# Six more wide slices with a rotated expert order, and a reordered tail: row copies, ranking, list building and the dynamic pair loop

A Trainium2 kernel in raw Bass, reviewed for correctness before it was run.

## The reference

~~~python
import numpy as np
import jax
import jax.numpy as jnp
def _softmax(x, axis=-1):
    return jax.nn.softmax(x, axis=axis)
def _gelu(x):
    return jax.nn.gelu(x, approximate=True)
def _silu(x):
    return jax.nn.silu(x)
def _sigmoid(x):
    return jax.nn.sigmoid(x)
def _layernorm(x, axis=-1, eps=1e-05):
    m = jnp.mean(x, axis=axis, keepdims=True)
    v = jnp.var(x, axis=axis, keepdims=True)
    return (x - m) / jnp.sqrt(v + eps)
def _scatter_add(tgt, idx, src, axis=0):
    return tgt.at[idx].add(src)
def _segment_sum(src, seg, n):
    return jax.ops.segment_sum(src, seg, n)
kernel_name = 'mk_adaln_ffn_d1_seqx_r4_4a0a41'
def setup_inputs(seed: int=0):
    np.random.seed(seed)
    _w = jnp.asarray
    def _rec_inputs():
        import jax
        import jax.numpy as jnp
        _rk = jax.random.key(seed)
        x = -7.109e-05 + 0.9999 * jax.random.normal(jax.random.fold_in(_rk, 1), (2, 1024, 256), jnp.float32)
        _lenS = 1024 - jax.random.randint(jax.random.fold_in(_rk, 7), (2,), 0, max(1, 1024 // 4) + 1, jnp.int32)
        _lenS2 = 1024 - jax.random.randint(jax.random.fold_in(_rk, 8), (2,), 0, max(1, 1024 // 4) + 1, jnp.int32)
        cond_1024 = 0.00191187 + 0.999416 * jax.random.normal(jax.random.fold_in(_rk, 11), (2, 256), jnp.float32)
        return (x, cond_1024)
    x, cond_1024 = _rec_inputs()
    def _L0_cond_setup():
        import jax, jax.numpy as jnp
        import numpy as np
        N, T, D, H = (64, 64, 256, 256)
        key = jax.random.key(seed)
        k1, k2, k3, k4 = jax.random.split(key, 4)
        x = jax.random.normal(k1, (N, T, D), dtype=jnp.float32)
        h0 = jax.random.normal(k2, (N, H), dtype=jnp.float32)
        Wx = jax.random.normal(k3, (D, H), dtype=jnp.float32) / jnp.sqrt(jnp.float32(D))
        Wh = jax.random.normal(k4, (H, H), dtype=jnp.float32) / jnp.sqrt(jnp.float32(H))
        b = jnp.zeros((H,), dtype=jnp.float32)
        return {'x': x, 'h0': h0, 'Wx': Wx, 'Wh': Wh, 'b': b}
    _L0_cond_all = _L0_cond_setup()
    _L0_cond_in = {k: v for k, v in _L0_cond_all.items() if k in ('Wx', 'Wh', 'b')}
    del _L0_cond_all
    def _L0_ffn_setup():
        import jax, jax.numpy as jnp
        import numpy as np
        B, S, H = (2, 512, 256)
        E, I, K = (8, 1024, 2)
        def _moe_forward(x, gate_w, wg, wu, wd):
            b, s, h = x.shape
            x_flat = x.reshape(-1, h)
            logits = x_flat @ gate_w.T
            top_v, top_i = jax.lax.top_k(logits, K)
            probs = jax.nn.softmax(top_v.astype(jnp.float32), axis=-1).astype(logits.dtype)
            one_hot = jax.nn.one_hot(top_i, E, dtype=probs.dtype)
            combine = jnp.einsum('tk,tke->et', probs, one_hot)
            def body(acc, ws):
                wge, wue, wde, we = ws
                hidden = jax.nn.silu(x_flat @ wge.T) * (x_flat @ wue.T)
                return (acc + we[:, None] * (hidden @ wde.T), None)
            out, _ = jax.lax.scan(body, jnp.zeros_like(x_flat), (wg, wu, wd, combine))
            return out.reshape(b, s, h)
        key = jax.random.key(seed)
        ks = jax.random.split(key, 5)
        scale_h = 1.0 / np.sqrt(H)
        scale_i = 1.0 / np.sqrt(I)
        x = jax.random.normal(ks[0], (B, S, H), dtype=jnp.float32)
        gate_w = jax.random.normal(ks[1], (E, H), dtype=jnp.float32) * scale_h
        wg = jax.random.normal(ks[2], (E, I, H), dtype=jnp.float32) * scale_h
        wu = jax.random.normal(ks[3], (E, I, H), dtype=jnp.float32) * scale_h
        wd = jax.random.normal(ks[4], (E, H, I), dtype=jnp.float32) * scale_i
        return {'x': x, 'gate_w': gate_w, 'wg': wg, 'wu': wu, 'wd': wd}
    _L0_ffn_all = _L0_ffn_setup()
    _L0_ffn_in = {k: v for k, v in _L0_ffn_all.items() if k in ('gate_w', 'wg', 'wu', 'wd')}
    del _L0_ffn_all
    return {'x': x, 'cond_1024': cond_1024, 'L0_cond_Wx': _L0_cond_in['Wx'], 'L0_cond_Wh': _L0_cond_in['Wh'], 'L0_cond_b': _L0_cond_in['b'], 'L0_ffn_gate_w': _L0_ffn_in['gate_w'], 'L0_ffn_wg': _L0_ffn_in['wg'], 'L0_ffn_wu': _L0_ffn_in['wu'], 'L0_ffn_wd': _L0_ffn_in['wd']}
def reference(x, cond_1024, L0_cond_Wx, L0_cond_Wh, L0_cond_b, L0_ffn_gate_w, L0_ffn_wg, L0_ffn_wu, L0_ffn_wd):
    import jax
    import jax.numpy as jnp
    def _L0_cond_ref(x, h0, Wx, Wh, b):
        import jax, jax.numpy as jnp
        import numpy as np
        N, T, D, H = (64, 64, 256, 256)
        xW = jnp.einsum('ntd,dh->nth', x, Wx) + b
        def step(prev_h, xw_t):
            next_h = jnp.tanh(xw_t + prev_h @ Wh)
            return (next_h, next_h)
        _, hs = jax.lax.scan(step, h0, jnp.swapaxes(xW, 0, 1))
        return jnp.swapaxes(hs, 0, 1)
    def _L0_ffn_ref(x, gate_w, wg, wu, wd):
        import jax, jax.numpy as jnp
        import numpy as np
        B, S, H = (2, 512, 256)
        E, I, K = (8, 1024, 2)
        def _moe_forward(x, gate_w, wg, wu, wd):
            b, s, h = x.shape
            x_flat = x.reshape(-1, h)
            logits = x_flat @ gate_w.T
            top_v, top_i = jax.lax.top_k(logits, K)
            probs = jax.nn.softmax(top_v.astype(jnp.float32), axis=-1).astype(logits.dtype)
            one_hot = jax.nn.one_hot(top_i, E, dtype=probs.dtype)
            combine = jnp.einsum('tk,tke->et', probs, one_hot)
            def body(acc, ws):
                wge, wue, wde, we = ws
                hidden = jax.nn.silu(x_flat @ wge.T) * (x_flat @ wue.T)
                return (acc + we[:, None] * (hidden @ wde.T), None)
            out, _ = jax.lax.scan(body, jnp.zeros_like(x_flat), (wg, wu, wd, combine))
            return out.reshape(b, s, h)
        return _moe_forward(x, gate_w, wg, wu, wd)
    x = x + _L0_ffn_ref(_L0_cond_ref(x, cond_1024, L0_cond_Wx, L0_cond_Wh, L0_cond_b), L0_ffn_gate_w, L0_ffn_wg, L0_ffn_wu, L0_ffn_wd)
    return x
_drawn_inputs = setup_inputs
def setup_inputs(seed=0):
    import zlib
    import numpy as np
    out = dict(_drawn_inputs(seed))
    spreads = {'L0_cond_b': (0.0, 0.1)}
    factors = {}
    for name, (base, spread) in spreads.items():
        noise = np.random.default_rng([zlib.crc32(name.encode()), seed]).standard_normal(out[name].shape)
        drawn = base * np.exp(spread * noise) if base else spread * noise
        out[name] = jnp.asarray(drawn.astype(out[name].dtype))
    for name, factor in factors.items():
        out[name] = (out[name] * factor).astype(out[name].dtype)
    return out
~~~

## The kernel before

This version passed the check below.

Parts that the change does not touch are left out, as marked.

~~~python
from contextlib import ExitStack
import concourse.bass as bass
from concourse import mybir
F32 = mybir.dt.float32
F16 = mybir.dt.float16
I32 = mybir.dt.int32
ALU = mybir.AluOpType
ACT = mybir.ActivationFunctionType
AX = mybir.AxisListType
P = 128
SCALE = 16.0
NEG = -3.0e38
PAD = 8
TURN_ROWS_AT = (3, 4)
TANH_AT, RANK_AT, X_HI_AT = 12, 14, 22
TICKS = 19
FIRST = 32
START, PERIOD, HALF_T = 208 + FIRST, 24, 12
R = 64
WIDE = 24
FRONT_AT = range(FIRST + 25, FIRST + 121, 12)
UNITS, FIRST_UNITS, FIRST_STEPS = 14, 24, 6
SILU_AT, HI_AT = (2, 8), (5, 11)
MUL_AT, LO_AT = (4, 10), (6, 0)
YT_AT, WEIGH_AT, X_OUT_AT = 12, (15, 18), (21, 22)
Y_TURN_AT, X_TURN_AT = (13, 14), (19, 20)
SLICE_AT, TAKE_AT, SHIFT_AT, PASS_AT = (7, 8, 9, 11), 19, (13, 14), 15
ADD_AT, SCATTER_AT = (16, 22), (0, 3, 6, 9)
EXTRA = 2
LAST_SCATTERS = (-10, -6, -4, -1)
def build(nc, xT, x, h0T, wx, wh, bias, gateT, w_all, tok0, out):
    B, T, D = x.shape
    H = wh.shape[0]
    E = gateT.shape[2]
    KC = H // P
    TOK = B * T
    STEPS = P // B
    N = T + FIRST
    NBLK = -(-N // STEPS)
    WCOL = w_all.shape[2]
    INNER = WCOL // (3 * KC)
    IC = INNER // P
    HC = IC // 2
    GU = KC * 2 * INNER
    QW = HC * R
    CHUNK = 512
    NCH = E * WCOL // CHUNK
    RING = 4
    REGION = TOK + P
    ROWP = H + PAD
    RT = 22
    NPAIR = (N - START) // PERIOD
    DYN = NPAIR + EXTRA
    J = E // 2
    W = 2 * TOK // R + J
    WL = W + 1
    BIG = 1.0e6
    SEEDS = -(-STEPS // 3) * 2 * B
# ... lines 59 to 61 left out
    rows_dram = nc.dram_tensor("expert_rows", (E * REGION, ROWP), F32, kind="Internal").ap()
# ... lines 63 to 66 left out
    def busy_act(n):
        p, o = pair_of(n)
        if p < -1 or (p == -1 and o not in X_OUT_AT):
            return False
        return o % HALF_T in SILU_AT + HI_AT or o in X_OUT_AT + WEIGH_AT + (YT_AT,)
    def rows_at(blk):
        return [tt for tt in range(5, STEPS) if not busy_act(blk * STEPS + tt)][:4]
    def late(blk):
        return max(1, rows_at(blk)[3] + 1 - RANK_AT)
    def first(blk):
        return 0 if blk else FIRST
    def x_hi_at(blk):
        if blk == 0:
            return FIRST + 3
        return [tt for tt in range(X_HI_AT, STEPS) if not busy_act(blk * STEPS + tt)][0]
    def scatter_steps(blk):
        n = blk * STEPS + TICKS + 1 + late(blk)
# ... lines 84 to 97 left out
    with ExitStack() as ctx:
        def sb(name, shape, dt):
            return ctx.enter_context(nc.sbuf_tensor(name, shape, dt))
        def ps(name, shape, dt):
            return ctx.enter_context(nc.psum_tensor(name, shape, dt))
        def sem(name):
            return ctx.enter_context(nc.semaphore(name))
# ... lines 105 to 236 left out
        s_row = sem("slice_rows_set")
        s_ls = sem("list_made")
        s_xrow = sem("pair_in")
        s_tk = sem("meta_taken")
        s_mv = sem("meta_passed_on")
        s_mt = sem("place_and_weight_set")
        s_xtp = sem("pair_turned")
        s_xt = sem("pair_T")
        s_g = sem("gate_done")
        s_u = sem("up_done")
        s_sil = sem("silu_done")
        s_hid = sem("hidden_done")
        s_hhi = sem("hT_hi_done")
        s_hlo = sem("hT_lo_done")
        s_d = sem("down_done")
        s_yt = sem("yT_copied")
        s_yb = sem("y_turned")
        s_y = sem("y_weighed")
        s_scat = sem("y_added")
        s_scat_last = sem("y_added_last")
        block = ctx.enter_context(nc.Block())
        def preact(n):
            blk, t = divmod(n, STEPS)
            c = blk % 2 * P + t // 3 * 2 * B
            return xw[n % 3][:, c:c + 2 * B]
        def fixed(v):
            return isinstance(v, int)
        def wide(p):
            return fixed(p) and p < WIDE
        def expert(p, half):
            return p % E if wide(p) else 2 * (p % (E // 2)) + half
        def parts(p):
            return p if wide(p) else 2 * p - WIDE
        LISTED, ENDS = 11, 8
        def end_of(eng, j):
            return eng.value_load(ends[0:1, j:j + 1], min_val=1 + j, max_val=W) + DYN
        def end_of_all(eng):
            eng.wait_ge(s_ls, ENDS)
            return end_of(eng, J - 1)
        def split_of(blk, tt):
            n = blk * STEPS + tt - 4 - FIRST
            return n if 0 <= n < 2 * NCH else None
        def half_stage(n):
            return stage[:, n // 2 % RING, (n % 2) * CHUNK // 2:(n % 2 + 1) * CHUNK // 2]
        @block.sync
        def _(sp):
            sp.dma_start(wx_sb, wx.rearrange("(k p) n -> p k n", p=P)).then_inc(s_wx, 16)
            sp.dma_start(xt, xT[:, :, 0:P]).then_inc(s_x, 16)
            sp.dma_start(b_sb[:], bias).then_inc(s_wx, 16)
            sp.dma_start(h0[:], h0T).then_inc(s_h0, 16)
            sp.dma_start(gate_sb, gateT).then_inc(s_gate, 16)
            sp.dma_start(tok[:], tok0).then_inc(s_gate, 16)
            def load_x(blk):
                sp.wait_ge(s_xlo, blk)
                sp.dma_start(xt, xT[:, :, blk * P:(blk + 1) * P]).then_inc(s_x, 16)
            def load_chunk(c):
                if c >= RING:
                    sp.wait_ge(s_cl, 2 * (c - RING + 1))
                sp.dma_start(stage[:, c % RING], w_cols[:, c * CHUNK:(c + 1) * CHUNK]).then_inc(s_st[c % RING], 16)
            def load_pair(p, groups):
                sp.wait_ge(s_sc, scattered(groups))
                sp.wait_ge(s_row, p + 1 if fixed(p) else set_count)
                if not fixed(p) or p > 0:
                    sp.wait_ge(s_xtp, 2 * p if fixed(p) else turned_count)
                    sp.wait_ge(s_tk, 3 * p if fixed(p) else taken_count)
# ... lines 302 to 310 left out
            for n in range(FIRST, N):
# ... lines 312 to 324 left out
                if o == SLICE_AT[1] and p >= -1:
                    if p == -1:
                        sp.wait_ge(s_fill, 16 * E)
                    load_pair(p + 1, counted(p + 1))
            for p in range(NPAIR + 1, DYN):
                load_pair(p, NBLK - 1)
            load_pair(DYN, NBLK)
            end = end_of_all(sp)
            set_count = sp.alloc_register("set_count")
            turned_count = sp.alloc_register("turned_count")
            taken_count = sp.alloc_register("taken_count")
            sp.reg_mov(set_count, DYN + 2)
            sp.reg_mov(turned_count, 2 * (DYN + 1))
            sp.reg_mov(taken_count, 3 * (DYN + 1))
            with sp.Fori(DYN + 1, end + 1) as p:
                load_pair(p, NBLK)
                sp.reg_add(set_count, set_count, 1)
# ... lines 342 to 345 left out
        def _(pe):
# ... lines 347 to 395 left out
            def ranks(i, g):
# ... lines 397 to 400 left out
                pe.matmul(p_cnt, all1[:], seen[:, 1 - i, :], start=False, stop=True,
                          skip_group_check=True).then_inc(s_rk, 1)
            def route(i, g, tt):
                blk = g + 1
                if tt == 0:
# ... lines 406 to 429 left out
            def gate_up(p, half, e, up, g, n0, n1):
# ... lines 431 to 441 left out
                for n in range(n0, n1):
# ... lines 443 to 445 left out
                    mm = pe.matmul(dst[:, at + c * cols:at + (c + 1) * cols], w[:, e, col:col + P],
                                   xs[:, xpart, 0:P] if wide(p) else xs[:, xpart, half * R:(half + 1) * R],
                                   start=(n % (3 * KC) == 0), stop=(n % (3 * KC) == 3 * KC - 1), skip_group_check=True)
                if n1 == each * 3 * KC:
                    mm.then_inc(s_u if up else s_g, 1)
            def down(p, half, e, g, n0, n1):
                q = 2 * p + half
                if n0 == 0:
                    if half == 0 and g == 0 and (not fixed(p) or p):
                        pe.wait_ge(s_yt, p)
                    pe.wait_ge(s_hlo, 2 * q + g + 1)
                cols, each = (P, HC // 2) if wide(p) else (R, HC)
                first = (2 * half + g) * each if wide(p) else g * each
                opens = g == 0 and (half == 0 or not wide(p))
                closes = g == 1 and (half == 1 or not wide(p))
                for n in range(n0, n1):
                    c, m = n // 6, n // 3 % 2
                    w, part = ((w_hi, hT_hi), (w_hi, hT_lo), (w_lo, hT_hi))[n % 3]
                    a = m * P if wide(p) else m * P + half * R
                    col = GU + (first + c) * H + m * P
                    mm = pe.matmul(p_yT[:, a:a + cols], w[:, e, col:col + P],
# ... lines 467 to 477 left out
            def tile(p, o, n):
# ... lines 479 to 484 left out
                if t < 0:
                    return 0
                if wide(t):
                    m0, m1 = n0 // 2, n1 // 2
                else:
# ... lines 490 to 501 left out
            def step(blk, i, tt):
# ... lines 503 to 505 left out
                pi, pt = (i, tt - 1) if tt else (1 - i, STEPS - 1)
                if not last and tt - first(blk) in (2, 3, 4):
                    pe.wait_ge(s_clr, 3 * blk + tt - first(blk) + 2)
                if n + 1 < N:
# ... lines 510 to 519 left out
                if p >= 0:
                    units += tile(p, o, n)
                if not last:
                    units += next_xw(blk, tt)
                if blk:
                    units += route(1 - i, blk - 1, tt)
                if p >= 1 and o in Y_TURN_AT:
                    turn_y(p - 1, Y_TURN_AT.index(o))
# ... lines 528 to 539 left out
            for n in range(15):
                pe.matmul(bank[(3, 4, 6)[n % 3]][:].rearrange("p (a c) -> p a c", a=4), all1[:],
                          all1[:].unsqueeze(1).to_broadcast([P, 4, P]), start=True, stop=True, skip_group_check=True)
            pe.wait_ge(s_whi, 1)
            pe.wait_ge(s_prep, 2)
            pe.wait_ge(s_xlo, 1)
            pe.wait_ge(s_clr, 3)
            for r in range(3):
                for n in range(12):
                    mm = xw_mm(0, r, n)
            mm.then_inc(s_xw, 1)
            pe.wait_ge(s_whi, 2)
            pe.wait_ge(s_prep, 3)
            pe.wait_ge(s_cp, 5)
            hi_products(FIRST)
            for n in range(FIRST, N):
                step(n // STEPS, n // STEPS % 2, n % STEPS)
            ALL = HC * 6
            def finish_pair(p, e):
                for g in range(2):
                    down(p, 1, e, g, 0, ALL)
            def both(p, half, e, g):
                for up in range(2):
                    gate_up(p, half, e, up, g, 0, ALL)
            def whole_pair(p, j, between=None):
                ea, eb = 2 * j, 2 * j + 1
                both(p, 0, ea, 0)
                for m in range(2):
                    turn_y(p - 1, m)
                both(p, 0, ea, 1)
                if between is not None:
                    between()
                both(p, 1, eb, 0)
                both(p, 1, eb, 1)
                for g in range(2):
                    down(p, 0, ea, g, 0, ALL)
                for part in range(2):
                    turn_x(p + 1, part)
                finish_pair(p, eb)
            g = NBLK - 1
            pe.wait_ge(s_hi, T + 1)
            pe.wait_ge(s_lo, T + 1)
            logits(g % 2, g)
            finish_pair(NPAIR - 1, expert(NPAIR - 1, 1))
            for part in range(2):
                turn_rows(g % 2, g, part)
            whole_pair(NPAIR, NPAIR % J, lambda: ranks(g % 2, g))
            to = []
            def load_ends():
                pe.wait_ge(s_ls, ENDS)
                to.extend(end_of(pe, j) for j in range(J))
            for p in range(NPAIR + 1, DYN):
                whole_pair(p, p % J, load_ends if p == DYN - 1 else None)
            for j in range(J):
                with pe.Fori(to[j - 1] if j else DYN, to[j]) as p:
                    whole_pair(p, j)
            for m in range(2):
                turn_y(to[J - 1] - 1, m)
        @block.scalar
        def _(act):
            def copy_rows(g, n):
                act.wait_ge(s_tr, g * 2 + 2)
                if n == 0 and g > 0:
                    act.wait_ge(s_sc, scattered(g))
                cols = slice((n % 2) * H, (n % 2 + 1) * H)
                act.copy(rows16[:, n // 2, cols], p_rows[:, cols]).then_inc(s_rows, 1)
            def tanh_weight(g):
                act.wait_ge(s_rt, g * RT + 10)
                act.activation(st[:, 6:7], st[:, 5:6], ACT.Tanh, scale=0.5 / SCALE).then_inc(s_tanh, 1)
            def x_out(p, part):
                act.wait_ge(s_xtp, 2 * p + 2)
                if not fixed(p):
                    act.wait_ge(s_u, 4 * p)
                elif p > 1:
                    act.wait_ge(s_u, 4 * p - 4)
                xs = x_Tb if fixed(p) and p < DYN and p % 2 else x_Ta
                act.copy(xs[:, KC * part:KC * (part + 1), :].rearrange("p c t -> p (c t)"),
                         p_x[:, KC * part * P:KC * (part + 1) * P]).then_inc(s_xt, 1)
            def silu(p, half, g):
                q = 2 * p + half
                act.wait_ge(s_g, 2 * q + g + 1)
                if not fixed(q) or q:
                    act.wait_ge(s_hlo, 2 * q + g - 1)
                act.activation(hid[:, g * QW:(g + 1) * QW], p_g[:, g * QW:(g + 1) * QW],
                               ACT.Silu, scale=1 / SCALE).then_inc(s_sil, 1)
            def hidden_hi(p, half, g):
                q = 2 * p + half
                act.wait_ge(s_hid, 2 * q + g + 1)
                if not fixed(q) or q > 1:
                    act.wait_ge(s_d, 2 * q + g - 3)
                act.copy(hT_hi[half][:, g * QW:(g + 1) * QW], hid[:, g * QW:(g + 1) * QW]).then_inc(s_hhi, 1)
            def copy_yT(p):
                act.wait_ge(s_d, 4 * p + 4)
                if not fixed(p) or p:
                    act.wait_ge(s_yb, p)
                act.copy(yT, p_yT[:, 0:2 * P]).then_inc(s_yt, 1)
            def weigh(p, half):
# ... lines 637 to 639 left out
                act.wait_ge(s_mt, 2 * parts(p) + 2 * half + 2)
                part = slice(0, P) if wide(p) else slice(half * R, (half + 1) * R)
                act.activation(y_sb[part, :], p_y[part, :], ACT.Copy,
                               scale=weight_now[part, 0:1]).then_inc(s_y, 1)
# ... lines 644 to 652 left out
            def step(blk, i, tt):
# ... lines 654 to 660 left out
                if p >= 0:
# ... lines 662 to 668 left out
                    if p >= 1 and o == YT_AT:
                        copy_yT(p - 1)
                    if p >= 1 and o in WEIGH_AT and (o == WEIGH_AT[0] or not wide(p - 1)):
                        weigh(p - 1, WEIGH_AT.index(o))
                if p >= -1 and o in X_OUT_AT:
                    x_out(p + 1, X_OUT_AT.index(o))
                if blk:
                    if tt in rows_at(blk):
                        copy_rows(blk - 1, rows_at(blk).index(tt))
                    if tt == TANH_AT:
                        tanh_weight(blk - 1)
                if blk < NBLK - 1 and tt == x_hi_at(blk):
                    act.wait_ge(s_x, 16 * (blk + 2))
                    act.wait_ge(s_xw, blk + 1)
                    act.copy(x_hi, xt).then_inc(s_xhi, 1)
                if split_of(blk, tt) is not None:
                    split(split_of(blk, tt))
            act.dma_start(wh_sb, wh.rearrange("(k p) n -> p k n", p=P)).then_inc(s_wh, 16)
            act.wait_ge(s_c, 1)
            act.activation(st[:, 7:8], all1[:, 0:1], ACT.Silu)
            act.wait_ge(s_wx, 32)
            act.activation(wx_hi, wx_sb, ACT.Copy, scale=SCALE).then_inc(s_whi, 1)
            act.wait_ge(s_x, 16)
            act.copy(x_hi, xt).then_inc(s_xhi, 1)
            act.wait_ge(s_wh, 16)
            act.activation(wh_hi[:], wh_sb, ACT.Copy, scale=SCALE).then_inc(s_whi, 1)
            act.wait_ge(s_h0, 16)
            act.copy(hi[:, 0, :, R - B:R], h0[:]).then_inc(s_hi, 1)
            hi_of(FIRST)
            for n in range(FIRST, N):
                step(n // STEPS, n // STEPS % 2, n % STEPS)
            def whole_pair(p, between=None):
                silu(p, 0, 0)
                if between is not None:
                    between()
                hidden_hi(p, 0, 0)
                silu(p, 0, 1)
                weigh(p - 1, 0)
                hidden_hi(p, 0, 1)
                silu(p, 1, 0)
                weigh(p - 1, 1)
                hidden_hi(p, 1, 0)
                silu(p, 1, 1)
                hidden_hi(p, 1, 1)
                for part in range(2):
                    x_out(p + 1, part)
                copy_yT(p)
            g = NBLK - 1
            copy_yT(NPAIR - 1)
            for n in range(4):
                copy_rows(g, n)
            whole_pair(NPAIR, lambda: tanh_weight(g))
            for p in range(NPAIR + 1, DYN):
                whole_pair(p)
            end = end_of_all(act)
            with act.Fori(DYN, end) as p:
                whole_pair(p)
            for half in range(2):
                weigh(end - 1, half)
        @block.vector
        def _(v):
            def present(g):
                return here[:, 0:1] if g == 0 else here[:, 1:2] if g == NBLK - 1 else None
            def route(i, g, tick):
                def done(k):
                    v.wait_ge(s_rt, g * RT + k)
                def op(o):
                    o.then_inc(s_rt, 1)
                if tick == 1:
                    v.wait_ge(s_lg, g + 1)
                    op(v.tensor_copy(lg[:], p_lg))
                if tick == 3:
                    done(1)
                    op(v.tensor_reduce(st[:, 0:1], lg[:], AX.X, ALU.max))
                if tick == 4:
                    done(2)
                    op(v.scalar_tensor_tensor(out=pick[:], in0=lg[:], scalar=st[:, 0:1], in1=rev[:],
                                              op0=ALU.is_equal, op1=ALU.mult))
                if tick == 5:
                    done(3)
                    op(v.tensor_reduce(st[:, 4:5], pick[:], AX.X, ALU.max))
                if tick == 6:
                    done(4)
                    op(v.tensor_scalar(oh1[:], rev[:], st[:, 4:5], None, ALU.is_equal))
                if tick == 7:
                    done(5)
                    op(v.scalar_tensor_tensor(out=lg2[:], in0=oh1[:], scalar=NEG, in1=lg[:],
                                              op0=ALU.mult, op1=ALU.add))
                if tick == 8:
                    done(6)
                    op(v.tensor_reduce(st[:, 1:2], lg2[:], AX.X, ALU.max))
                if tick == 9:
                    done(7)
                    op(v.scalar_tensor_tensor(out=pick[:], in0=lg2[:], scalar=st[:, 1:2], in1=rev[:],
                                              op0=ALU.is_equal, op1=ALU.mult))
                if tick == 10:
                    done(8)
                    op(v.tensor_reduce(st[:, 4:5], pick[:], AX.X, ALU.max))
                    op(v.tensor_tensor(st[:, 5:6], st[:, 0:1], st[:, 1:2], ALU.subtract))
                if tick == 11:
                    done(10)
                    if present(g) is None:
                        op(v.tensor_scalar(oh2[:], rev[:], st[:, 4:5], None, ALU.is_equal))
                    else:
                        op(v.tensor_scalar(oh2[:], rev[:], st[:, 4:5], present(g), ALU.is_equal, ALU.mult))
                if tick == 12:
                    done(11)
                    if present(g) is None:
                        op(v.tensor_tensor(chosen[:], oh1[:], oh2[:], ALU.add))
                    else:
                        op(v.scalar_tensor_tensor(out=chosen[:], in0=oh1[:], scalar=present(g), in1=oh2[:],
                                                  op0=ALU.mult, op1=ALU.add))
                if tick == 13:
                    done(12)
                    op(v.tensor_tensor(seen[:, 1 - i, :], seen[:, i, :], chosen[:], ALU.add))
                if tick == 15:
                    v.wait_ge(s_rk, g + 1)
                    done(13)
                    op(v.tensor_tensor(rank[:], p_rank, base[:], ALU.add))
                if tick == 16:
                    done(14)
                    op(v.tensor_tensor_reduce(pick[:], oh1[:], rank[:], 1.0, 0.0, ALU.mult, ALU.add, st[:, 2:3]))
                if tick == 17:
                    done(15)
                    op(v.tensor_tensor_reduce(pick[:], oh2[:], rank[:], 1.0, 0.0, ALU.mult, ALU.add, st[:, 3:4]))
# ... lines 794 to 796 left out
                    op(v.tensor_scalar(meta[:, 0, 1:2], st[:, 6:7], 0.5 / SCALE, 0.5 / SCALE, ALU.mult, ALU.add))
                if tick == 18:
                    op(v.tensor_scalar(meta[:, 1, 1:2], st[:, 6:7], -0.5 / SCALE, 0.5 / SCALE, ALU.mult, ALU.add))
                    op(v.tensor_copy(meta[:, :, 0:1], tok[:].unsqueeze(1).to_broadcast([P, 2, 1])))
                if tick == 19:
                    done(19)
                    op(v.tensor_scalar(tok[:], tok[:], float(STEPS), None, ALU.add))
# ... lines 804 to 809 left out
            def make_slice(p, k, es=None):
                if es is None:
                    es = slice(expert(p, 0), expert(p, 1) + 1)
                begin, limit = taken[:, es], have[:, es]
                if wide(p):
                    begin, limit = begin.to_broadcast([P, 2]), limit.to_broadcast([P, 2])
                if k == 0:
                    if not fixed(p) or p:
                        v.wait_ge(s_xrow, 32 * p)
                        v.wait_ge(s_sl, 5 * p)
                        v.wait_ge(s_tk, 3 * p)
                    if fixed(p):
                        v.wait_ge(s_cnt, NBLK if p == DYN else NBLK - 1 if p > NPAIR else counted(p))
                    v.scalar_tensor_tensor(out=upto2[:], in0=begin, scalar=float(P if wide(p) else R), in1=limit,
                                           op0=ALU.add, op1=ALU.min).then_inc(s_sl, 1)
                elif k == 1:
                    v.wait_ge(s_sl, 5 * p + 1)
                    if wide(p):
                        v.tensor_tensor(row_now[:], upto2[0:1, :], row_off[:], ALU.add).then_inc(s_row, 1)
                    else:
                        v.tensor_scalar(row_now[:], upto2[0:1, :], -float(R), None, ALU.add).then_inc(s_row, 1)
                    v.tensor_tensor(pos2[:], upto2[:], in_wide[:] if wide(p) else in_half[:], ALU.add).then_inc(s_sl, 1)
                elif k == 2:
                    v.wait_ge(s_sl, 5 * p + 2)
                    v.tensor_tensor(val2[:], pos2[:], begin, ALU.is_ge).then_inc(s_sl, 1)
                else:
                    v.wait_ge(s_sl, 5 * p + 3)
                    v.tensor_reduce(valid[:], val2[:], AX.X, ALU.add).then_inc(s_sl, 1)
                    v.tensor_copy(taken[:, es], upto2[:, 0:1] if wide(p) else upto2[:]).then_inc(s_sl, 1)
            def whole_slice(p, es=None):
                for k in range(4):
                    make_slice(p, k, es)
            def listed_slice(p):
                j = v.value_load(which[0:1, bass.ds(p - DYN, 1)], min_val=0, max_val=J - 1)
                whole_slice(p, bass.ds(j * 2, 2))
            def make_list(k):
                e3 = early[:, 0:J * J].rearrange("p (i j) -> p i j", i=J)
                if k == 0:
                    v.wait_ge(s_cnt, NBLK)
                    v.wait_ge(s_sl, 5 * DYN)
                    o = v.scalar_tensor_tensor(out=need[:], in0=have[:], scalar=float(R - 1), in1=taken[:],
                                               op0=ALU.add, op1=ALU.subtract)
# ... lines 852 to 903 left out
            def shift(p, half):
                v.wait_ge(s_mv, p + 1)
                if wide(p):
                    if p:
                        v.wait_ge(s_scat, 16 * parts(p))
                    v.tensor_copy(place_wide[:], meta_mid[:, 0:1]).then_inc(s_mt, 1)
                    v.tensor_copy(weight_now[:], meta_mid[:, 1:2]).then_inc(s_mt, 1)
                    return
                alone = fixed(p) and wide(p - 1)
                v.wait_ge(s_scat, 16 * parts(p) if alone else 16 * parts(p) - 16 + 16 * half)
                part = slice(half * R, (half + 1) * R)
# ... lines 915 to 921 left out
            def tile(p, o):
# ... lines 923 to 929 left out
                if o in SLICE_AT:
                    make_slice(p + 1, SLICE_AT.index(o))
                if p >= 1 and o in SHIFT_AT and (o == SHIFT_AT[0] or not wide(p - 1)):
                    shift(p - 1, SHIFT_AT.index(o))
                if p >= 0 and o == PASS_AT:
# ... lines 935 to 937 left out
            def step(blk, i, tt):
# ... lines 939 to 942 left out
                v.tensor_tensor(lo[:, i, :, B * tt:B * tt + B],
                                h32[:, 4 * (tt % 2):4 * (tt % 2) + 4].rearrange("p (c b) -> p c b", c=2),
                                hi[:, i, :, B * tt:B * tt + B], ALU.subtract).then_inc(s_lo, 1)
                if tt - first(blk) < 3 and not last:
                    v.tensor_copy(xw[n % 3][:, (1 - i) * P:(1 - i) * P + SEEDS], seed_cols).then_inc(s_clr, 1)
                if not last and tt == x_hi_at(blk) + 1:
                    v.wait_ge(s_xhi, blk + 2)
                    v.tensor_tensor(x_lo, xt, x_hi, ALU.subtract).then_inc(s_xlo, 1)
                if tt and split_of(blk, tt - 1) is not None:
                    split(split_of(blk, tt - 1))
                if tt == 0 and blk and split_of(blk - 1, STEPS - 1) is not None:
                    split(split_of(blk - 1, STEPS - 1))
                if p >= -1:
                    tile(p, o)
                if blk:
                    tick = tt if tt < RANK_AT else tt - late(blk)
                    if tt < RANK_AT or tick >= RANK_AT:
                        route(1 - i, blk - 1, tick)
                    if n == count_step(blk):
                        count(blk - 1)
                if n >= N - 4:
                    make_slice(NPAIR + 1, n - (N - 4))
            v.memset(all1[:], 1.0).then_inc(s_c, 1)
            v.memset(seen[:], 0.0).then_inc(s_c, 1)
# ... lines 967 to 995 left out
            v.wait_ge(s_padc, 4)
            v.tensor_copy(in_half[0:R, 0:1], hrow[0:R, 0:1]).then_inc(s_c, 1)
            v.tensor_scalar(in_wide[0:R, 0:1], hrow[0:R, 0:1], -float(R), None, ALU.add).then_inc(s_c, 1)
            v.tensor_scalar(in_wide[R:P, 1:2], hrow[R:P, 0:1], -float(R), None, ALU.add).then_inc(s_c, 1)
            v.tensor_scalar(in_half[R:P, 1:2], hrow[R:P, 0:1], -float(R), None, ALU.add).then_inc(s_c, 1)
            v.tensor_copy(taken[:], base[:]).then_inc(s_c, 1)
            v.wait_ge(s_c, 7)
            for n in range(FIRST, N):
                step(n // STEPS, n // STEPS % 2, n % STEPS)
            def nothing(n):
                pass
            def whole_pair(p, jobs=nothing):
                times_up(p, 0, 0)
                shift(p - 1, 0)
                jobs(0)
                hidden_lo(p, 0, 0)
                jobs(1)
                times_up(p, 0, 1)
                jobs(2)
                hidden_lo(p, 0, 1)
                jobs(3)
                times_up(p, 1, 0)
                shift(p - 1, 1)
                pass_on(p)
                jobs(4)
                hidden_lo(p, 1, 0)
                times_up(p, 1, 1)
                jobs(5)
                hidden_lo(p, 1, 1)
                take(p + 1)
            def lists(k0, k1):
                for k in range(k0, k1):
                    make_list(k)
            g = NBLK - 1
            route(g % 2, g, 1)
            hidden_lo(NPAIR - 1, 1, 1)
            for tick in range(3, 14):
                route(g % 2, g, tick)
            def count_and_place(n):
                if n == 2:
                    count(g)
                    route(g % 2, g, 15)
                    route(g % 2, g, 16)
                if n == 3:
                    route(g % 2, g, 17)
                    route(g % 2, g, 18)
                    route(g % 2, g, 19)
                if n >= 4:
                    lists((0, 2)[n - 4], (2, 5)[n - 4])
            def list_and_slice(n):
                if n == 0:
                    whole_slice(DYN, slice(0, 2))
                if n >= 1:
                    lists((5, 7, 8, 9, 10)[n - 1], (7, 8, 9, 10, 11)[n - 1])
            whole_pair(NPAIR, count_and_place)
            whole_pair(NPAIR + 1, list_and_slice)
            end = end_of_all(v)
            with v.Fori(DYN, end) as p:
                whole_pair(p, lambda n: n == 0 and listed_slice(p + 1))
            for half in range(2):
                shift(end - 1, half)
        @block.gpsimd
        def _(pool):
            def iota(out, pattern, base_, mult=0):
                return pool.iota(out, pattern, base=base_, channel_multiplier=mult,
                                 allow_small_or_imprecise_dtypes=True)
            pool.memset(ident32[:], 0.0).then_inc(s_cp, 1)
            pool.memset(tri[:], 1.0).then_inc(s_cp, 1)
            pool.memset(tri4[:], 1.0).then_inc(s_padc, 1)
            pool.memset(pad[:], 0.0).then_inc(s_padc, 1)
            pool.wait_ge(s_cp, 2)
            pool.affine_select(out=ident32[:], in_=ident32[:], compare_op=ALU.not_equal, fill=1.0, base=0,
                               pattern=[[-1, P]], channel_multiplier=1).then_inc(s_cp, 1)
            pool.affine_select(out=tri[:], in_=tri[:], compare_op=ALU.is_gt, fill=0.0, base=0,
                               pattern=[[1, P]], channel_multiplier=-1)
            iota(rev[:], [[-1, E]], E)
            iota(base[:], [[REGION, E]], P).then_inc(s_cp, 1)
            pool.memset(hi[:, 0, :, 0:R - B], 0.0)
            pool.memset(lo[:, 0, :, 0:R - B], 0.0)
            pool.wait_ge(s_cp, 4)
            pool.tensor_copy(ident16[:], ident32[:]).then_inc(s_cp, 1)
            iota(hrow[:], [[0, 1]], -R, 1)
            iota(trash[:], [[0, 1]], TOK, 1).then_inc(s_padc, 1)
            pool.wait_ge(s_padc, 3)
            pool.affine_select(out=tri4[:], in_=tri4[:], compare_op=ALU.is_ge, fill=0.0, base=0,
                               pattern=[[1, J], [-1, J]], channel_multiplier=0)
            iota(row_off[:], [[R, 2]], -2 * R)
            iota(hcol[:], [[1, WL]], 0).then_inc(s_padc, 1)
            def scatter_rows(blk, n, at=None):
                half, k = divmod(n, 2)
                if at is not None:
                    pool.wait_ge(s_hi, at - FIRST + 1)
                pool.wait_ge(s_rt, RT * blk)
# ... lines 1089 to 1097 left out
            def add_static(p, half):
                if not wide(p):
                    add_half(p, half, parts(p) + half + 1, 16 * parts(p) + 16 * half)
                elif half == 0:
# ... lines 1102 to 1106 left out
            for n in range(FIRST, N):
# ... lines 1108 to 1111 left out
                if p >= 1 and o in ADD_AT:
                    add_static(p - 1, ADD_AT.index(o))
            add_static(NPAIR - 1, 0)
            for k in pieces(NBLK):
                scatter_rows(NBLK, k)
            add_static(NPAIR - 1, 1)
            for p in range(NPAIR, DYN - 1):
                for half in range(2):
                    add_static(p, half)
            end = end_of_all(pool)
            weighed = pool.alloc_register("weighed_count")
            added = pool.alloc_register("added_count")
            pool.reg_mov(weighed, parts(DYN - 1) + 1)
            pool.reg_mov(added, 16 * parts(DYN - 1))
            with pool.Fori(DYN - 1, end - 1) as p:
                for half in range(2):
                    add_half(p, half, weighed, added)
# ... lines 1129 to 1134 left out
def kernel(x, cond_1024, L0_cond_Wx, L0_cond_Wh, L0_cond_b, L0_ffn_gate_w, L0_ffn_wg, L0_ffn_wu, L0_ffn_wd):
# ... lines 1136 to 1161 left out
    args = [nc.dram_tensor(k, v.shape, mybir.dt.from_np(v.dtype), kind="ExternalInput").ap() for k, v in arrays.items()]
    out = nc.dram_tensor("out", (b * t + P, d), F32, kind="ExternalOutput").ap()
# ... lines 1164 to 1167 left out
~~~

## The change

The change raises the number of 128-row single-expert slices from 24 to 30. It starts their rotation at expert 6, so that the following half-width pairs continue with experts 4 and 5. In the tail it spreads the last group's row copies and gate weight over the first static pair, and ranks, counts and places that group later in the pair. The pair list is built during the second static pair, and each dynamic iteration makes the next slice first, so that its rows are fetched while the current pair computes.

~~~diff
--- before.py
+++ after.py
@@ -16,9 +16,9 @@
 TICKS = 19
 FIRST = 32
 START, PERIOD, HALF_T = 208 + FIRST, 24, 12
 R = 64
-WIDE = 24
+WIDE, WIDE_FIRST = 30, 6
 FRONT_AT = range(FIRST + 25, FIRST + 121, 12)
 UNITS, FIRST_UNITS, FIRST_STEPS = 14, 24, 6
 SILU_AT, HI_AT = (2, 8), (5, 11)
 MUL_AT, LO_AT = (4, 10), (6, 0)
@@ -263,9 +263,9 @@
             return isinstance(v, int)
         def wide(p):
             return fixed(p) and p < WIDE
         def expert(p, half):
-            return p % E if wide(p) else 2 * (p % (E // 2)) + half
+            return (p + WIDE_FIRST) % E if wide(p) else 2 * (p % (E // 2)) + half
         def parts(p):
             return p if wide(p) else 2 * p - WIDE
         LISTED, ENDS = 11, 8
         def end_of(eng, j):
@@ -566,11 +566,11 @@
                 both(p, 0, ea, 0)
                 for m in range(2):
                     turn_y(p - 1, m)
                 both(p, 0, ea, 1)
+                both(p, 1, eb, 0)
                 if between is not None:
                     between()
-                both(p, 1, eb, 0)
                 both(p, 1, eb, 1)
                 for g in range(2):
                     down(p, 0, ea, g, 0, ALL)
                 for part in range(2):
@@ -588,9 +588,10 @@
             def load_ends():
                 pe.wait_ge(s_ls, ENDS)
                 to.extend(end_of(pe, j) for j in range(J))
             for p in range(NPAIR + 1, DYN):
-                whole_pair(p, p % J, load_ends if p == DYN - 1 else None)
+                whole_pair(p, p % J)
+            load_ends()
             for j in range(J):
                 with pe.Fori(to[j - 1] if j else DYN, to[j]) as p:
                     whole_pair(p, j)
             for m in range(2):
@@ -696,29 +697,36 @@
             act.copy(hi[:, 0, :, R - B:R], h0[:]).then_inc(s_hi, 1)
             hi_of(FIRST)
             for n in range(FIRST, N):
                 step(n // STEPS, n // STEPS % 2, n % STEPS)
-            def whole_pair(p, between=None):
+            def nothing(n):
+                pass
+            def whole_pair(p, between=nothing):
                 silu(p, 0, 0)
-                if between is not None:
-                    between()
+                between(0)
                 hidden_hi(p, 0, 0)
                 silu(p, 0, 1)
+                between(1)
                 weigh(p - 1, 0)
                 hidden_hi(p, 0, 1)
                 silu(p, 1, 0)
                 weigh(p - 1, 1)
+                between(2)
                 hidden_hi(p, 1, 0)
                 silu(p, 1, 1)
                 hidden_hi(p, 1, 1)
                 for part in range(2):
                     x_out(p + 1, part)
                 copy_yT(p)
             g = NBLK - 1
+            def rows_and_weight(n):
+                if n < 2:
+                    copy_rows(g, 2 * n)
+                    copy_rows(g, 2 * n + 1)
+                else:
+                    tanh_weight(g)
             copy_yT(NPAIR - 1)
-            for n in range(4):
-                copy_rows(g, n)
-            whole_pair(NPAIR, lambda: tanh_weight(g))
+            whole_pair(NPAIR, rows_and_weight)
             for p in range(NPAIR + 1, DYN):
                 whole_pair(p)
             end = end_of_all(act)
             with act.Fori(DYN, end) as p:
@@ -1022,8 +1030,9 @@
                 times_up(p, 1, 1)
                 jobs(5)
                 hidden_lo(p, 1, 1)
                 take(p + 1)
+                jobs(6)
             def lists(k0, k1):
                 for k in range(k0, k1):
                     make_list(k)
             g = NBLK - 1
@@ -1031,28 +1040,26 @@
             hidden_lo(NPAIR - 1, 1, 1)
             for tick in range(3, 14):
                 route(g % 2, g, tick)
             def count_and_place(n):
-                if n == 2:
+                if n == 5:
                     count(g)
-                    route(g % 2, g, 15)
-                    route(g % 2, g, 16)
-                if n == 3:
-                    route(g % 2, g, 17)
+                    for tick in (15, 16, 17):
+                        route(g % 2, g, tick)
+                if n == 6:
                     route(g % 2, g, 18)
                     route(g % 2, g, 19)
-                if n >= 4:
-                    lists((0, 2)[n - 4], (2, 5)[n - 4])
-            def list_and_slice(n):
-                if n == 0:
+                    lists(0, 1)
                     whole_slice(DYN, slice(0, 2))
+            def list_pairs(n):
                 if n >= 1:
-                    lists((5, 7, 8, 9, 10)[n - 1], (7, 8, 9, 10, 11)[n - 1])
+                    lists((1, 2, 3, 4, 5, 8)[n - 1], (2, 3, 4, 5, 8, LISTED)[n - 1])
             whole_pair(NPAIR, count_and_place)
-            whole_pair(NPAIR + 1, list_and_slice)
+            whole_pair(NPAIR + 1, list_pairs)
             end = end_of_all(v)
             with v.Fori(DYN, end) as p:
-                whole_pair(p, lambda n: n == 0 and listed_slice(p + 1))
+                listed_slice(p + 1)
+                whole_pair(p)
             for half in range(2):
                 shift(end - 1, half)
         @block.gpsimd
         def _(pool):
~~~

## The check

The check is the build for the chip, then a run in the instruction-level simulator with its race detector on. The run must end, and the outputs must be finite and agree with the reference within bounds. The ways it can end:

A. it passes
B. a data race: two accesses to the same memory (SBUF, PSUM or DRAM) that nothing orders, a PSUM bank conflict among them
C. a semaphore race: a wait that different increments can meet, or an increment or clear that is not ordered with a wait and can change what the wait sees
D. deadlock or hang: instructions wait on each other for ever, whether the build finds the cycle, the simulator stops, or the run times out
E. NaN or inf turns up in an output or on the way
F. wrong values: finite, but they differ from the reference by more than the check allows
G. a read of memory that was never written or still holds another tile's data, or an access out of bounds
H. the build refuses the kernel: no space, an operand or instruction that the hardware rules do not allow, or a check of the builder such as low-precision accumulation
I. the chip stops the program with an error

## The review, before the run

**Constants.** N=1056, NBLK=17, NPAIR=34, DYN=36, J=4, WL=69.

**Wide slices and experts: safe.**
- `(p + WIDE_FIRST) % E` runs 6,7,0,…; p=29 gives 3.
- Half-width pairs follow: p=30 takes experts 4,5, p=33 takes 2,3, p=34 takes 4,5 and p=35 takes 6,7. `whole_slice(DYN, slice(0, 2))` takes 0,1.
- `taken` and `have` make every slice correct whatever the rotation.
- `parts` is continuous: parts(29)=29, parts(30)=30, parts(35)=40. The `s_mt`, `s_y` and `s_scat` targets shift together.
- The boundary pair is still even, and `alone` handles it.
- Weight splitting ends near step 228, before START=240, so starting with expert 6 finds its weights ready.

**Row copies and ranks: no cycle found.**
- The scalar engine copies rows after `silu(34,0,0)` and `silu(34,0,1)`. PE ranks after `both(p, 1, eb, 0)`, which needs neither the ranks nor the later routing.
- `tanh_weight` needs `s_rt` g*RT+10, reached before the pair. It precedes `silu(34,1,1)`, hence vector job 5 with tick 17.
- If `p_rank` shares a bank with `p_rows`, `ranks` needs its own `s_rows` wait. Those lines are not shown.

**Count, slice 36 and scatter: safe.**
- `count(16)` in job 5 precedes slice 36, which waits `s_cnt` 17.
- `take(35)` needs only load 35, which waits on groups through 15, so placing the last group in job 6 cannot block it.
- The Pool engine's last scatter waits for `s_rt` 22*17, reached in job 6. `shift(34,1)` needs the add that follows that scatter, and comes a pair later.
- `make_list(0)` reads `taken` before slice 36 overwrites columns 0:2. The overwrite waits on `s_sl` increments from later vector instructions, which retire in order.

**PE ends: safe.** `load_ends` waits `s_ls` 8, reached in vector job 5 of pair 35. Nothing before that point needs PE to have loaded them.

**List against dynamic slice: the least trusted place.**
- `list_pairs(6)` issues list steps 8, 9 and 10 after `take(36)`, as the last work of pair 35. Three steps after the ends, with values up to J-1, look like the construction of `which`.
- Next comes `end_of_all(v)`, which waits only `s_ls >= ENDS`, that is 8.
- The loop now opens with `listed_slice(p + 1)`. Its first action is `v.value_load(which[0:1, bass.ds(p - DYN, 1)], ...)`, reading `which[1]`.
- `s_ls` reaches LISTED=11 only when step 10 completes. No visible wait asks for 11. The waits inside `make_slice` (`s_xrow`, `s_sl`, `s_tk`) come after the load and do not concern the list.

The old order was protected indirectly. Step 10 preceded `hidden_lo(35,1,1)`, whose `s_hlo` released PE's last `down` of pair 35. PE's gate products for pair 36 followed, then the scalar engine's `silu(36,0,0)`, then `times_up(36,0,0)`. Only after that did the vector engine load `which`.

The change breaks this chain at both ends. Steps 8–10 now follow `hidden_lo` and `take`, and the load precedes `times_up`. Program order is not enough: the Trainium skill's "VectorE: DVE Perf Modes" says the drain between vector instructions does not make a same-engine read-after-write safe. A register load running ahead of the datapath is no better placed. The rest of the kernel waits on its own vector semaphores for this reason.

A final `s_ls` wait at LISTED inside the omitted end of `make_list` would close the gap. The visible consumer path has none. Without it, the write of `which` and the load are unordered; a stale value would also pick the wrong expert pair.

**Numerics.** The arithmetic formulas are unchanged; only the slicing and the order of additions move.

Chances: A 33, B 52, C 2, D 4, E 1, F 4, G 3, H 1, I 0.

Forecast: B

## The result

The version failed with a data race.

~~~text
RaceCondition: Single-core race (core 0)
READ(which) without proper synchronization with prior op WRITE(which) which is DVE instruction #2477, but this READ is only synchronized with DVE instructions through #2476.
Prior Instruction I-36991 : DVE TensorCopy wait:S[list_made]>=10 out=[dt.int32@which_set:[[69, 1], [1, 69]]] in=[dt.float32@pair_at_set:[[69, 1], [1, 69]]]  update:S[list_made]++1
Current Instruction I-37014 : DVE TensorLoad out=[R[DVE_tmp_load_which_37007]] in=[dt.int32@which_set:R[DVE_tmp_37012][[69, 1], [1, 1]], dt.int32@which_set:R[DVE_tpb_base_hi][[69, 1], [1, 1]]] 
~~~

## The repair

A later version passed the same check. Against the failing version:

~~~diff
--- before.py
+++ after.py
@@ -1050,18 +1050,19 @@
                     route(g % 2, g, 19)
                     lists(0, 1)
                     whole_slice(DYN, slice(0, 2))
             def list_pairs(n):
                 if n >= 1:
                     lists((1, 2, 3, 4, 5, 8)[n - 1], (2, 3, 4, 5, 8, LISTED)[n - 1])
             whole_pair(NPAIR, count_and_place)
             whole_pair(NPAIR + 1, list_pairs)
             end = end_of_all(v)
+            v.wait_ge(s_ls, LISTED)
             with v.Fori(DYN, end) as p:
                 listed_slice(p + 1)
                 whole_pair(p)
             for half in range(2):
                 shift(end - 1, half)
         @block.gpsimd
         def _(pool):
             def iota(out, pattern, base_, mult=0):
                 return pool.iota(out, pattern, base=base_, channel_multiplier=mult,
~~~

## Why

The fault is an unordered write and read of `which`, both issued by the vector engine.

**The write.** The change rewrote the vector job list as `lists((1, 2, 3, 4, 5, 8)[n - 1], (2, 3, 4, 5, 8, LISTED)[n - 1])`. Job 6 therefore runs list steps 8, 9 and 10. The new `jobs(6)` stands after `take(p + 1)`, so in pair 35 these steps are the vector engine's last work before the dynamic loop. The tool shows the final one: a `TensorCopy` from `pair_at_set` to `which_set` that waits `S[list_made]>=10` and then increments `list_made`. It brings the count to 11, which is `LISTED`.

**The read.** Next comes `end = end_of_all(v)`, whose only wait is `eng.wait_ge(s_ls, ENDS)`, that is 8. The loop then opens with `listed_slice(p + 1)`. Its first statement is `v.value_load(which[0:1, bass.ds(p - DYN, 1)], min_val=0, max_val=J - 1)`. On the first trip that is column 1. The waits in `make_slice` come after this load.

**The message.** The last wait on `s_ls` before the load that covers new work is the copy's own wait for 10. That wait covers the step that raised the count to 10 but not the copy. This fits the wording: the write is #2477 and the read is synchronized only "through #2476". That #2476 is list step 9 is inferred.

**Why the old order passed.** No wait for 11 shows there either, but a longer chain covered the copy:
- Step 10 ran in old job 5, ahead of `hidden_lo(35,1,1)`.
- PE's `down(35, 1, …, 1)` waits `s_hlo` 2·71+1+1 = 144, the increment of that `hidden_lo`.
- PE's gate products for pair 36 follow in program order, and the scalar engine's `silu(36,0,0)` waits for them.
- The vector engine loaded `which` only after `times_up(36,0,0)`.

The last link is inferred, since the body of `times_up` is left out. The change moved the write behind `hidden_lo` and the read in front of `times_up`.

**The repair.** It adds one line before the loop, `v.wait_ge(s_ls, LISTED)`. The eleventh increment belongs to the copy itself, so passing the wait means that the copy has completed. This is a cure: it orders the write before the read on the writer's own completion. One wait outside the loop is enough if the list is built only once, and every visible call to `lists` lies before the loop.

The repaired version differs in nothing else and passes. The 30 wide slices, `WIDE_FIRST`, the spread row copies, the later ranks and the moved `load_ends()` are therefore not at fault in this check. The new job order opened the gap, and it and the earlier slice pass once the wait stands.

**Not settled.** The failing run does not show which value the load would have returned. No run shows whether moving only the write or only the read would have raced.

## On a chip

It could do harm on a chip: a stale `which` entry could make the slice of another expert pair than the list intends, and so put rows under the wrong weights. The Trainium skill's page "VectorE: DVE Perf Modes" reports stale values measured on trn2 for a same-engine read directly after a write with no semaphore, but its cases are operands of vector and scalar engine instructions, and one intervening vector instruction removed the effect there. Nothing shown measures a register load such as this `TensorLoad`, and here the load of `ends` and the loop entry also stand between, so the harm is possible but not demonstrated.

## The review in hindsight

The review was right, and named the exact pair: list step 10 writing `which` and the `value_load` in `listed_slice`. The deciding step compared counts: `end_of_all(v)` "waits only `s_ls >= ENDS`, that is 8", while "`s_ls` reaches LISTED=11 only when step 10 completes". It then asked what had covered the gap before the change, and found the chain through `hidden_lo`, PE and `silu` that both moves cut.

It inferred that steps 8 to 10 build `which` from their place in the list. The tool confirmed this for the last step.

The 33 per cent left on a pass fits the review's remark that a wait for 11 at the omitted end of `make_list` would close the gap. That was a fair doubt, because those lines are not shown; the tool text and the repair show that no such wait took effect.

## What to carry to other kernels

When a change moves a producer later or a consumer earlier, list the waits that used to stand between them, including indirect ones through other engines. A reorder can drop an ordering that no line stated. Where one semaphore counts the steps of a build, check each reader against the count of the step that writes its buffer: a wait for 8 covers `ends` but not `which`, made at 11. Program order on one engine does not replace that wait.
